# A change to a kernel

A Trainium2 kernel in raw Bass. Each change is traced through the code before it is run; then its result is given, and at the end why.

## The inputs

From the reference program:

~~~python
kernel_name = 'mk_gnn_resnorm_d4_gnn_r64_0a89d3'
~~~

The reference program's inputs, by name, type and shape:

~~~text
x: float32 [100000, 48]
src: int32 [25000]
dst: int32 [25000]
edge_attr_40: float32 [25000, 40]
edge_attr_48: float32 [25000, 48]
edge_weight: float32 [25000]
node_type_119: int32 [100000]
node_vec: float32 [100000]
L0_gnn_eps: float32 [1]
L1_gnn_W: float32 [48, 48]
L1_gnn_b: float32 [48]
L2_gnn_W: float32 [48, 48]
L2_gnn_b: float32 [48]
L3_gnn_W1: float32 [48, 40]
L3_gnn_b1: float32 [48]
L3_gnn_W2: float32 [48, 48]
L3_gnn_b2: float32 [48]
L3_gnn_emb: float32 [119, 32]
L3_gnn_adaptW: float32 [32, 32]
L3_gnn_gamma: float32 [48]
L3_gnn_beta: float32 [48]
~~~

## The kernel

This version passes the check below. Parts that the changes do not touch are left out, as marked.

~~~python
from contextlib import ExitStack, contextmanager
import concourse.bass as bass
from concourse import mybir
P = 128
D = 48
N = 100000
CN = 784
NP = P * CN
E = 25000
CE = 196
EP = P * CE
R = 28
H = 14
NBLK = CE // R
DBLK = CN // R
PER = DBLK // NBLK
XW = 52
YW = D + 1
RW = 99
DIS, PLACE = D + 49, D + 50
A_DIM = 40
EW = 91
Z = 120
G = 32
EPS = 1e-5
SORT_C = 256
REC_PAIRS, SRC_PAIRS, LAST_PAIRS = 6, (2, 3, 4, 5), 4
SORT_P = EP // SORT_C
GROUPS = -(-CE // 8)
EARLY = {12: 0, 13: 1}
MESSAGES = {2 * (c - 1) if c < 13 else GROUPS: c for c in range(2, 14)}
AT_START = {0: 2, 1: 3, 2: 4, 3: 5, 4: 6, 5: 7, 8: 11}
AT_END = {5: 8, 6: 9, 7: 10, 8: 12, 9: 13}
FIRST = ((0, 16), (16, R))
PIECES = ((0, 7), (7, 7)) + tuple((c * H, H) for c in range(1, CE // H))
SKIP = float(1 << 20)
HALF_NODES = NP // 2
UP, DOWN = 256 - HALF_NODES, 65536 + 256 + HALF_NODES - 1
# ... lines 39 to 43 left out
    def __init__(self, sem, step=1):
        self.sem, self.step, self.n, self.turn = sem, step, 0, 0
    def add(self):
        self.n += self.step
        return self.step
    def up(self, times=1):
        self.n += self.step * times
        return self.now()
    def now(self):
        return self.turn + self.n
def sort_turns():
    now, turns = 0, []
    for m in range(1, 16):
        if m > 8:
            turns.append(now)
            now = (now + 1 + m - 8) % 2
            turns.append(now)
            now = (now + 1) % 2
        now = (now + min(m, 8)) % 2
    return turns, now
@contextmanager
def loop(eng, times, per):
    with eng.Fori(0, times) as i:
        before = {c: c.n for c in per}
        for c, k in per.items():
            c.turn = i * (k * c.step)
        yield i
        for c, k in per.items():
            assert c.n - before[c] == k * c.step, (c.sem, c.n - before[c], k * c.step)
            c.turn = 0
    for c, k in per.items():
        c.n = before[c] + times * k * c.step
def bass_gnn(nc, A, OUT):
    ALU, ACT, X = mybir.AluOpType, mybir.ActivationFunctionType, mybir.AxisListType.X
    ctx = ExitStack()
    with ctx:
        def sb(name, shape, dt=F32):
            return ctx.enter_context(nc.sbuf_tensor(name, shape, dt))
        def sem(name):
            return ctx.enter_context(nc.semaphore(name))
        def dram(name, shape, dt=F32):
            return nc.dram_tensor(name, shape, dt, kind="Internal").ap()
        XA = dram("xa_table", [NP, XW])
# ... lines 87 to 89 left out
        REC = dram("edge_records", [EP, RW])
        RECB = dram("records_by_src", [EP, RW])
        H2 = dram("h2_by_src", [EP, D])
        SRC_D = dram("src_by_dst", [EP + 2], I32)
        DST_D = dram("dst_by_dst", [EP + 2], I32)
        EW_D = dram("ew_by_dst", [EP])
        EA48_D = dram("ea48_by_dst", [EP, D])
        EA40_D = dram("ea40_by_dst", [A_DIM, CE, P])
        ZT = dram("types_of_src", [CE, P], BF16)
        SRT = dram("sorted_src", [P * SORT_C + 2], I32)
        def blk(table, k, w=D):
            return table.rearrange("(p c) d -> p c d", p=P)[:, bass.ds(k * R, R), 0:w]
        MG = sb("MG", [P, 1 + CE, D])
        M = MG[:, 1:1 + CE, :]
        XD = sb("XD", [P, CE, XW])
        XS = XD[:, :, 0:D]
        GX = sb("GX", [P, CE, RW - D])
# ... lines 107 to 128 left out
        pre = sb("pre", [P, CE])
        suf = sb("suf", [P, CE])
        end = sb("end", [P, CE])
# ... lines 132 to 136 left out
        t0 = sb("t0", [P, CE])
# ... lines 138 to 154 left out
        c2e = sb("c2e", [P, 1])
# ... lines 156 to 166 left out
        su = sub[:, :, :].rearrange("p h w -> p (h w)")[:, 0:R * D].rearrange("p (c d) -> p c d", d=D)
# ... lines 168 to 206 left out
        PS = ctx.enter_context(nc.psum_tensor("PS", [P, 8 * 512], F32))
# ... lines 208 to 212 left out
        t0P = psS[:, 0:CE]
        rbcP, gammaP, betaP = (psS[:, CE + k * D:CE + (k + 1) * D] for k in range(3))
        carryP = psG[:, 384 - D:384]
        W = D * (H + 1)
        maskC, maskT = (PS[:, at:at + W].rearrange("p (d c) -> p d c", d=D) for at in (4 * 512, 0))
        factorP = PS[:, W:W + 2 * R * D].rearrange("p (h c d) -> p h c d", h=2, d=D)
        halfP = PS[:, W:W + H * D].rearrange("p (c d) -> p c d", d=D)
        ROWS = tuple(f"rows{c}" for c in range(CE // H))
        S = {n: sem(n) for n in (
# ... lines 222 to 237 left out
        FROM_DMA = ("look", "g_ld", "g_fill", "g_st", "consts", "edges", "ea48", "xa_ld0", "xa_ld1", "ld0", "ld1",
# ... lines 239 to 241 left out
        def views(*names):
            return [Count(S[n], 16 if n in FROM_DMA else 1) for n in names]
        block = ctx.enter_context(nc.Block())
        @block.sync
        def _(sp):
# ... lines 247 to 262 left out
            for j, name in enumerate(("b2", "gamma", "beta")):
                sp.dma_start(rows[:, j, :], A[name].broadcast_to([P, D])).then_inc(consts.sem, consts.add())
            sp.dma_start(c2e[:, :], A["eps"].broadcast_to([P, 1])).then_inc(consts.sem, consts.add())
            def sort_edges():
                g_ld, g_sorted, g_rows, g_ea, g_st = views("g_ld", "g_sorted", "g_rows", "g_ea", "g_st")
# ... lines 268 to 293 left out
            def load_edges(src, dst, weight, ea):
                n, m = edges.n, ea48.n
                for to, of in ((srcI[:, :], src[1:EP + 1]), (dstI[:, :], dst[1:EP + 1]),
                               (t0[:, :].bitcast(I32), dst[2:EP + 2]), (cnt[:, :].bitcast(I32), dst[0:EP]),
                               (ew, weight)):
                    sp.dma_start(to, of.rearrange("(p c) -> p c", p=P)).then_inc(edges.sem, edges.add())
                sp.dma_start(M, ea.rearrange("(p c) d -> p c d", p=P)).then_inc(ea48.sem, ea48.add())
                sp.dma_start(vb[0:SORT_P, :].bitcast(I32), src[1:EP + 1].rearrange("(p c) -> p c", p=SORT_P)
                             ).then_inc(S["srt_in"], 16)
                edges.n, ea48.n = n, m
# ... lines 304 to 314 left out
            def xa_load(h, k):
                sp.dma_start(din[:, h, :], blk(A["xaux"], k, XW).rearrange("p c d -> p (c d)")
                    ).then_inc(xld[h].sem, xld[h].add())
            def xa_store(h, k):
                sp.wait_ge(col_ready.sem, col_ready.up())
                sp.dma_start(blk(XA, k, XW).rearrange("p c d -> p (c d)"), din[:, h, :]
                    ).then_inc(st[h].sem, st[h].add())
# ... lines 322 to 335 left out
            def load(h, k, table, w):
                sp.wait_ge(in_free.sem, in_free.up())
                sp.dma_start(din[:, h, 0:R * w], blk(table, k, w).rearrange("p c d -> p (c d)")
                    ).then_inc(ld[h].sem, ld[h].add())
            def store(h, k, tables):
                sp.wait_ge(out_ready.sem, out_ready.up())
                for buf, table in tables:
                    sp.dma_start(blk(table, k, buf.shape[3]), buf[:, h, :, :]).then_inc(st[h].sem, st[h].add())
# ... lines 344 to 395 left out
            def scattered():
                for h in range(2):
                    sp.wait_ge(sc[h].sem, sc[h].up(CE))
# ... lines 399 to 402 left out
        def _(pool):
# ... lines 404 to 409 left out
            def gather_turn(table, w, of, c, **skip):
                h = c % 2
                pool.wait_ge(ring_free.sem, ring_free.up())
                for t in range(H):
                    pool.indirect_dma_start(
                        ring[:, h, t, 0:w], None, table,
                        bass.IndirectOffsetOnAxis(ap=of[:, c * H + t:c * H + t + 1], axis=0), **skip
                            ).then_inc(fill[h].sem, fill[h].add())
            rows, xs_free = views(*ROWS), views("xs_free")[0]
            def gather_in_place(table, w, of, free=None):
                for c in range(CE // H):
                    if free:
                        pool.wait_ge(free.sem, free.up())
                    for t in range(c * H, c * H + H):
                        pool.indirect_dma_start(
                            XD[:, t, 0:w], None, table, bass.IndirectOffsetOnAxis(ap=of[:, t:t + 1], axis=0)
                                ).then_inc(rows[c].sem, rows[c].add())
            def gather(table, w, of, first=0, **skip):
                for c in range(first, CE // H):
                    gather_turn(table, w, of, c, **skip)
                for h in range(2):
                    pool.wait_ge(fill[h].sem, fill[h].now())
            rb_st, (ring_read,) = views("rb_st0", "rb_st1"), views("ring_read")
            def ring_used(h):
                pool.wait_ge(ring_read.sem, ring_read.up())
                pool.wait_ge(rb_st[h].sem, rb_st[h].up())
            def gather_records(of):
                for c in range(CE // H):
                    if c >= 2:
                        ring_used(c % 2)
                    gather_turn(REC, RW, of, c)
            def gather_h2(of):
                filled, (h2_free,) = views("h2_fill0", "h2_fill1", "h2_fill2", "h2_fill3"), views("h2_free")
                for c in range(CE // H):
                    pool.wait_ge(h2_free.sem, h2_free.up())
                    for t in range(H):
                        pool.indirect_dma_start(
                            ring4[:, c % 4, t, :], None, H2,
                            bass.IndirectOffsetOnAxis(ap=of[:, c * H + t:c * H + t + 1], axis=0),
                            bounds_check=last_edge, oob_is_err=False
                                ).then_inc(filled[c % 4].sem, filled[c % 4].add())
            def scatter(table, rows_of=stage, halved=False):
                for c in range(CE // H):
                    h = c % 2
                    pool.wait_ge(rows_ready.sem, rows_ready.up())
                    for t in range(H):
                        if halved and c == 0 and t == H // 2:
                            pool.wait_ge(rows_ready.sem, rows_ready.up())
                        pool.indirect_dma_start(
                            table, bass.IndirectOffsetOnAxis(ap=put[:, c * H + t:c * H + t + 1], axis=0),
                            rows_of[:, h, t, :], None, bounds_check=last_row, oob_is_err=False
                                ).then_inc(sc[h].sem, sc[h].add())
            def scattered():
                for h in range(2):
                    pool.wait_ge(sc[h].sem, sc[h].now())
            def sort_edges():
                g_own, g_fill, g_free = views("g_pool", "g_fill", "g_free")
                pool.wait_ge(S["g_places"], 1)
                with loop(pool, CE // H, {g_own: 1, g_fill: H, g_free: 1}) as c:
                    nc.gpsimd.tensor_copy(idx[:, 0, :], srcI[:, bass.ds(c * H, H)]).then_inc(g_own.sem, g_own.add())
                    pool.wait_ge(g_own.sem, g_own.now())
                    pool.sem_inc(S["pool_turns"], 1)
                    for t in range(H):
                        pool.indirect_dma_start(
                            ring[:, 0, t, 0:EW], None, A["erec"],
                            bass.IndirectOffsetOnAxis(ap=idx[:, 0, t:t + 1], axis=0)).then_inc(g_fill.sem, g_fill.add())
                    pool.wait_ge(g_fill.sem, g_fill.now())
                    pool.sem_inc(S["g_rows"], 1)
# ... lines 478 to 506 left out
        def _(act):
# ... lines 508 to 512 left out
            def stage_free(h):
                if staged[h]:
                    act.wait_ge(sc[h].sem, sc[h].up(H))
                staged[h] += 1
# ... lines 517 to 520 left out
            def before(c, h, to=maskT):
                nc.scalar.activation(terms[:, h, :, 0:1],
                                     MG[:, bass.ds(c * H, 1), :].rearrange("p c d -> p d c"), ACT.Copy
                                     ).then_inc(spread.sem, spread.add())
                nc.scalar.activation(to[:, :, 1:H + 1],
                                     cont[:, bass.ds(c * H, H)].unsqueeze(1).broadcast_to([P, D, H]),
                                     ACT.Copy).then_inc(spread.sem, spread.add())
            def give_back(c, h):
                act.wait_ge(scanned.sem, scanned.up())
                nc.scalar.activation(M[:, bass.ds(c * H, H), :],
                                     sums[:, h, :, 1:H + 1].rearrange("p d c -> p c d"), ACT.Copy
                                     ).then_inc(returned.sem, returned.add())
                act.wait_ge(returned.sem, returned.now())
            def squares(units):
                for h, u in units:
                    act.wait_ge(centered.sem, centered.up())
                    nc.scalar.activation(sq[:, h, :, :], u, ACT.Square).then_inc(S["squared"], 1)
            def roots(units, scale=1.0 / D):
                for h, u in units:
                    act.wait_ge(var_ready.sem, var_ready.up())
                    nc.scalar.activation(std[:, h, :], var[:, h, :], ACT.Sqrt, bias=lneps[:, 0:1],
                                         scale=scale).then_inc(S["std_ready"], 1)
            def norm(units, scale=1.0 / D):
                squares(units)
                roots(units, scale)
            def evacuate(groups=range(4), tall=96):
                for g in groups:
                    w = 256 if g == 3 else 512
                    act.wait_ge(trans.sem, trans.up())
                    nc.scalar.activation(hT[0:tall, g % 2, 0:w], psT[g % 2][0:tall, 0:w], ACT.Copy
                                         ).then_inc(S["hT_ready"], 1)
            def to_stage(of, i, halves=(0, 1)):
                if 0 in halves:
                    act.wait_ge(rows_new.sem, rows_new.up())
                for h in halves:
                    stage_free(h)
                    nc.scalar.activation(stage[:, h, :, :], of[:, bass.ds((2 * i + h) * H, H), :], ACT.Copy
                                         ).then_inc(S["rows_ready"], 1)
            def function(of, what=ACT.Sqrt):
                act.wait_ge(ask.sem, ask.up())
                nc.scalar.activation(of, of, what).then_inc(S["act_done"], 1)
            pair = [(0, du[:, 0, :, :]), (1, du[:, 1, :, :])]
            xld = views("xa_ld0", "xa_ld1")
            def degrees(k):
                for h in range(2):
                    act.wait_ge(xld[h].sem, xld[h].up())
                    rows_of, cols = din[:, h, :].rearrange("p (c w) -> p c w", w=XW), bass.ds((k + h) * R, R)
                    nc.scalar.activation(rows_of[:, :, D + 2], cum[:, cols], ACT.Copy).then_inc(own.sem, own.add())
                    nc.scalar.activation(rows_of[:, :, D + 3], deg[:, cols], ACT.Copy).then_inc(own.sem, own.add())
                    act.wait_ge(own.sem, own.now())
                    act.sem_inc(S["col_ready"], 1)
# ... lines 572 to 592 left out
            def to_stage1(c):
                if c % 2 == 0:
                    act.wait_ge(rows_new.sem, rows_new.up())
                h, cols = c % 2, bass.ds(c * H, H)
                stage_free(h)
                nc.scalar.activation(stage1[:, h, :, 0:D], XS[:, cols, :], ACT.Copy).then_inc(own.sem, own.add())
                nc.scalar.activation(stage1[:, h, :, D], XD[:, cols, D + 3], ACT.Copy).then_inc(own.sem, own.add())
                act.wait_ge(own.sem, own.now())
                act.sem_inc(S["rows_ready"], 1)
# ... lines 602 to 644 left out
            def update():
                evacuate()
                norm(pair[:1])
            evacuate()
            for h, (a, b) in enumerate(FIRST):
# ... lines 650 to 655 left out
                stage_free(h)
                nc.scalar.activation(stage[:, h, :, :], XS[:, h * H:(h + 1) * H, :], ACT.Copy).then_inc(S["rows_ready"], 1)
            for i in range(1, 4):
                update()
# ... lines 660 to 684 left out
            def dense_pair():
                squares(pair)
                for h in range(2):
                    act.wait_ge(var_ready.sem, var_ready.up())
                    nc.scalar.activation(std[:, h, :], var[:, h, :], ACT.Sqrt, bias=lneps[:, 0:1], scale=1.0 / D
                                         ).then_inc(own.sem, own.add())
                    nc.scalar.activation(std2[:, h, :], var[:, h, :], ACT.Sqrt, bias=eps2[:, 0:1],
                                         scale=(1.0 + EPS) / D).then_inc(own.sem, own.add())
                    act.wait_ge(own.sem, own.now())
                    act.sem_inc(S["std_ready"], 1)
                norm(pair)
            def records(c, h):
                cols = bass.ds(c * H, H)
                act.wait_ge(fill[h].sem, fill[h].up(H))
                act.dma_start(by_src[:, cols, :], ring[:, h, :, :]).then_inc(rb_st[h].sem, rb_st[h].add())
                nc.scalar.activation(nv[:, cols], ring[:, h, :, 2 * D], ACT.Copy).then_inc(own.sem, own.add())
                nc.scalar.activation(put4[:, cols], ring[:, h, :, PLACE], ACT.Copy).then_inc(own.sem, own.add())
                act.wait_ge(own.sem, own.now())
                act.sem_inc(S["ring_free"], 1)
                before(c, h)
                give_back(c, h)
# ... lines 706 to 715 left out
            def refill(h):
                nc.scalar.activation(ring4[:, h, :, :], rows[:, 0, :].unsqueeze(1).broadcast_to([P, H, D]), ACT.Copy
                                     ).then_inc(own.sem, own.add())
                act.wait_ge(own.sem, own.now())
            def load_back(c, h):
                act.dma_start(back[:, h, :, :], by_src[:, bass.ds(c * H, H), :]).then_inc(rb_ld[h].sem, rb_ld[h].add())
            h2_rows = H2.rearrange("(p c) d -> p c d", p=P)
            for h in range(2):
# ... lines 724 to 778 left out
        def _(pe):
            T = nc.tensor
# ... lines 781 to 784 left out
            def flip():
                pe.wait_ge(ask.sem, ask.up())
                T.transpose(psG[0:D + 1, 0:P], tail[:, :], ident[:, :]).then_inc(S["pe_done"], 1)
            def flip_back(at):
                pe.wait_ge(ask.sem, ask.up())
                T.transpose(psG[:, P:P + D + 1], shT[:, at:at + P], ident[0:D + 1, 0:D + 1]).then_inc(S["pe_done"], 1)
            def product(blocks, weights, w=D, parts=False):
                tall = D + w
                def turn(k):
                    rows_of, h = blocks[k // 4]
                    g = k % 4
                    if g == 0 and h is not None:
                        pe.wait_ge(ld[h].sem, ld[h].up())
                    for j in range(2 if g == 3 else 4):
                        at = 2 * (4 * g + j) * w
                        last = T.transpose(psT[g % 2][0:tall, j * P:(j + 1) * P], rows_of[:, at:at + tall], ident[:, :])
                    last.then_inc(S["trans"], 1)
# ... lines 802 to 846 left out
            def count_edges(g, start, stop):
                pe.wait_ge(hot.sem, hot.up())
                if g == 0:
                    pe.wait_ge(lane_hot.sem, lane_hot.up())
                for c in range(2):
                    last = T.matmul((psA, psB)[c][:, 0:CN // 2], ohp[:, lane_hot.n % 2, g, :],
                                    ohc[:, g, c * (CN // 2):(c + 1) * (CN // 2)],
                                    start=start, stop=stop, skip_group_check=True)
                last.then_inc(S["counted"], 1)
# ... lines 856 to 882 left out
            def hidden(k):
                pe.wait_ge(mld[k % 3].sem, mld[k % 3].up(2))
                pe.sem_inc(S["pe_turns"], 1)
                T.matmul(psA[0:2 * D, :], wm1[:, :], eaT[k % 3], start=True, stop=True).then_inc(S["mlp_t"], 1)
# ... lines 887 to 908 left out
            def products(weights, parts=False):
                for i in range(NBLK):
                    pe.wait_ge(h_ready.sem, h_ready.up())
                    product([(su_rows, None)], weights, D, parts and i == 0)
# ... lines 913 to 924 left out
        def _(dve):
            V = nc.vector
            own, = views("dve")
            def one(instruction):
                instruction.then_inc(own.sem, own.add())
                dve.wait_ge(own.sem, own.now())
            def along(t, w=D):
                return t.unsqueeze(2).broadcast_to([P, t.shape[1], w])
            def down(t, n=R):
                return t.unsqueeze(1).broadcast_to([P, n, t.shape[1]])
            act_done, pe_done = views("act_done", "pe_done")
# ... lines 936 to 939 left out
            def ask_act():
                dve.sem_inc(S["ask_act"], 1)
                dve.wait_ge(act_done.sem, act_done.up())
            def ask_pe():
                dve.sem_inc(S["ask_pe"], 1)
                dve.wait_ge(pe_done.sem, pe_done.up())
# ... lines 946 to 967 left out
            V.tensor_copy(key[:, :], dstI[:, :]).then_inc(own.sem, own.add())
            one(V.tensor_copy(keyn[:, :], t0[:, :].bitcast(I32)))
            one(V.tensor_tensor(end[:, :], key[:, :], keyn[:, :], ALU.is_gt))
            one(V.tensor_reduce(carry[:, 0:1], end[:, :], X, ALU.add))
            one(V.tensor_copy(tail[:, :], carry[:, 0:1].broadcast_to([P, D + 1])))
            ask_pe()
# ... lines 974 to 978 left out
                def one(instruction):
                    instruction.then_inc(own.sem, own.add())
                    dve.wait_ge(own.sem, own.now())
# ... lines 982 to 1002 left out
                def compare(d):
                    (lo, hi), (a, b) = ([v[:, :].rearrange("p (b two d) -> p b two d", two=2, d=d)[:, :, j, :]
                                         for j in range(2)] for v in now)
                    V.tensor_tensor(a, lo, hi, ALU.min).then_inc(own.sem, own.add())
                    one(V.tensor_tensor(b, lo, hi, ALU.max))
                    now.reverse()
                def turned():
                    answered()
                    one(V.tensor_copy(now[1][:, :], psT[0][:, 0:SORT_C]))
                    now.reverse()
                def negate(m):
                    v = now[0][:, :].rearrange("p (b two d) -> p b two d", two=2, d=1 << m)[:, :, 1, :]
                    one(V.tensor_scalar(v, v, -1.0, None, ALU.mult))
# ... lines 1016 to 1047 left out
                def ask():
                    dve.sem_inc(S["g_ask"], 1)
                def answered():
                    dve.wait_ge(g_turned.sem, g_turned.up())
# ... lines 1052 to 1074 left out
            def flipped(to, column):
                one(V.tensor_copy(tail[:, :], column.broadcast_to([P, D + 1])))
                ask_pe()
                one(V.tensor_copy(to[:, :], psG[0:D + 1, 0:P]))
            def order(key, after, before):
                V.tensor_tensor(end[:, :], key, after, ALU.not_equal).then_inc(own.sem, own.add())
                one(V.tensor_tensor(cont[:, :], key, before, ALU.is_equal))
                V.tensor_scalar(carry[:, 0:1], end[:, CE - 1:CE], -1.0, 1.0, ALU.mult, ALU.add
                    ).then_inc(own.sem, own.add())
                one(V.tensor_scalar(pre[:, :], key, key[:, 0:1], cont[:, 0:1], ALU.is_equal, ALU.mult))
                one(V.tensor_scalar(suf[:, :], key, key[:, CE - 1:CE], carry[:, 0:1], ALU.is_equal, ALU.mult))
                flipped(fullT, pre[:, CE - 1:CE])
            def writers(node):
                one(V.tensor_scalar(t0[:, :], end[:, :], -SKIP, SKIP, ALU.mult, ALU.add))
                one(V.tensor_tensor(t0[:, :], t0[:, :], node, ALU.add))
                one(V.tensor_copy(put[:, :], t0[:, :]))
                dve.sem_inc(S["idx_ready"], 1)
            dve.wait_ge(S["edges"], 16 * 5)
            V.tensor_copy(key[:, :], dstI[:, :]).then_inc(own.sem, own.add())
            V.tensor_copy(keyn[:, :], t0[:, :].bitcast(I32)).then_inc(own.sem, own.add())
            one(V.tensor_copy(nv[:, :], cnt[:, :].bitcast(I32)))
            order(key[:, :], keyn[:, :], nv[:, :])
            flipped(restT, suf[:, 0:1])
            writers(key[:, :])
            one(V.tensor_copy(colf, srcI[:, :]))
# ... lines 1100 to 1112 left out
            for i in range(CE // R):
                for t in range(R):
                    g = t % 4
                    dve.wait_ge(counted.sem, counted.up())
                    V.tensor_scalar(ohc[:, g, :], iota[:, :], colf[:, bass.ds(i * R + t, 1)], None, ALU.is_equal
                                    ).then_inc(S["hot"], 1)
            dve.wait_ge(counted.sem, counted.up(4))
# ... lines 1120 to 1141 left out
            def scan(h, by):
                part = slice(h * D * (H + 1), (h + 1) * D * (H + 1))
                return V.tensor_tensor_scan(sums_row[:, part], by[:, :, :].rearrange("p d c -> p (d c)"),
                                            terms_row[:, part], 0.0, ALU.mult, ALU.add)
            def summed(h, parts=3, by=maskT):
                dve.wait_ge(spread.sem, spread.up(parts))
                scan(h, by).then_inc(scanned.sem, scanned.add())
            dve.wait_ge(S["srt_in"], 32)
            def ask():
                dve.sem_inc(S["ask_pe"], 1)
            def answered():
                dve.wait_ge(pe_done.sem, pe_done.up())
            ordering = sort(own, ask, answered, pos2)
            def sort_to_turn():
                for step in ordering:
                    if step == "turn":
                        break
            dve.wait_ge(S["ea48"], 16)
            for i in range(2 * NBLK):
                dve.wait_ge(rows_in[i].sem, rows_in[i].up(H))
                cols = bass.ds(i * H, H)
                V.tensor_tensor(terms[:, 0, :, 1:H + 1].rearrange("p d c -> p c d"), M[:, cols, :], XS[:, cols, :],
                                ALU.add
                                ).then_inc(own.sem, own.add())
                V.tensor_copy(maskC[:, :, 1:H + 1], cont[:, cols].unsqueeze(1).broadcast_to([P, D, H])
                              ).then_inc(own.sem, own.add())
                V.tensor_copy(zs[:, cols], XD[:, cols, D + 1].bitcast(I32)).then_inc(own.sem, own.add())
                one(V.tensor_copy(terms[:, 0, :, 0:1], MG[:, bass.ds(i * H, 1), :].rearrange("p c d -> p d c")))
                one(V.tensor_scalar(terms[:, 0, :, 1:H + 1], terms[:, 0, :, 1:H + 1], 0.0, None, ALU.max))
                one(scan(0, maskC))
# ... lines 1172 to 1180 left out
            def counts(of):
                one(V.tensor_tensor_scan(cnt[:, :], cont[:, :], of, 0.0, ALU.mult, ALU.add))
            def carries(with_counts, last=M[:, CE - 1, :]):
# ... lines 1184 to 1192 left out
                one(V.tensor_copy(carry[:, :], psG[:, P:P + D + 1]))
                one(V.tensor_copy(shift, carry[:, 0:D]))
                if with_counts:
                    one(V.scalar_tensor_tensor(cnt[:, :], pre[:, :], carry[:, D:D + 1], cnt[:, :], ALU.mult, ALU.add))
            def carried(cols, mask=pre, n=R, work=su):
                one(V.tensor_tensor(work[:, :, :], along(mask[:, cols]), down(shift), ALU.mult))
                one(V.tensor_tensor(M[:, cols, :], M[:, cols, :], work[:, :, :], ALU.add))
            mean, inverse, shift = muP, srsP, carryP
            def norm(units, factor=None, free=False, stores=False, keep=None):
                for h, x, u, out in units:
                    V.tensor_reduce(mean[:, h, :], x, X, ALU.add).then_inc(own.sem, own.add())
                dve.wait_ge(own.sem, own.now())
                for h, x, u, out in units:
                    V.scalar_tensor_tensor(u, along(mean[:, h, :]), -1.0 / D, x, ALU.mult, ALU.add
                                           ).then_inc(S["centered"], 1)
                for h, x, u, out in units:
                    dve.wait_ge(squared.sem, squared.up())
                    if free:
                        dve.sem_inc(S["in_free"], 1)
                    V.tensor_reduce(var[:, h, :], sq[:, h, :, :], X, ALU.add).then_inc(S["var_ready"], 1)
                for h, x, u, out in units:
                    dve.wait_ge(std_ready.sem, std_ready.up())
                    V.reciprocal(inverse[:, h, :], std[:, h, :]).then_inc(own.sem, own.add())
                    if keep:
                        V.tensor_copy(keep(h), var[:, h, :]).then_inc(own.sem, own.add())
                dve.wait_ge(own.sem, own.now())
                for h, x, u, out in units:
                    if stores:
                        dve.wait_ge(st[h].sem, st[h].now())
                    if factor is None:
                        V.tensor_tensor(out, u, along(inverse[:, h, :]), ALU.mult).then_inc(own.sem, own.add())
                    else:
                        V.scalar_tensor_tensor(out, u, factor, along(inverse[:, h, :]), ALU.mult, ALU.mult
                                               ).then_inc(own.sem, own.add())
                dve.wait_ge(own.sem, own.now())
            NORM1, NORM2 = 3, 6
            DU = [du[:, h, :, :] for h in range(2)]
            DO = [do[:, h, :, :] for h in range(2)]
            pair = [(h, DU[h], DU[h], DO[h]) for h in range(2)]
            def wide(h, w):
                return din[:, h, 0:R * w].rearrange("p (c w) -> p c w", w=w)[:, :, 0:D]
            ask_pe()
            one(V.tensor_copy(ztb[:, :, :], psT[0][0:CE // 2, 0:2 * P].rearrange("c (a p) -> c a p", a=2)))
            dve.sem_inc(S["zt_ready"], 1)
            one(V.memset(t0[:, :], 1.0))
            counts(t0[:, :])
            carries(True)
            one(V.scalar_tensor_tensor(c2s[:, :], c2e[:, :], 1.0 / D, c2e[:, :], ALU.mult, ALU.mult))
            for i in range(NBLK):
                for q in range(PER // 2):
                    for h in range(2):
                        dve.wait_ge(ld[h].sem, ld[h].up())
                    norm([(h, wide(h, XW), DU[h], do1[:, h, :, 0:D]) for h in range(2)], factor=c2e[:, 0:1], free=True,
                         stores=True)
                    for h in range(2):
                        V.tensor_copy(do1[:, h, :, D], deg[:, bass.ds((PER * i + 2 * q + h) * R, R)]
                                      ).then_inc(own.sem, own.add())
                    dve.wait_ge(own.sem, own.now())
                    for h in range(2):
                        st[h].n += 32
                    dve.sem_inc(S["out_ready"], 2)
            for i in range(0, NBLK, 2):
                units = []
                for h in range(min(2, NBLK - i)):
                    cols, work = bass.ds((i + h) * R, R), (su, DU[1])[h]
                    carried(cols, work=work)
                    for c in (2 * (i + h), 2 * (i + h) + 1):
                        dve.wait_ge(rows_in[c].sem, rows_in[c].up(H))
                    one(V.scalar_tensor_tensor(work[:, :, :], XS[:, cols, :], c2e[:, 0:1], M[:, cols, :],
                                               ALU.mult, ALU.add))
                    units.append((h, work[:, :, :], work[:, :, :], XS[:, cols, :]))
                norm(units)
                dve.sem_inc(S["rows_new"], len(units))
            def taken(h, x):
                for g in range(4):
                    n = 4 if g == 3 else 8
                    dve.wait_ge(mm.sem, mm.up())
                    V.scalar_tensor_tensor(DU[h][:, 8 * g:8 * g + n, :],
                                           psO[(4 * h + g) % 5][:, 0:n * D].rearrange("p (c d) -> p c d", d=D), 0.0,
                                           x(g, n), ALU.max, ALU.add).then_inc(mm_used.sem, mm_used.add())
            ring_read, = views("ring_read")
            def messages(h):
                dve.wait_ge(fill[h].sem, fill[h].up(H))
                V.tensor_tensor(terms[:, h, :, 1:H + 1].rearrange("p d c -> p c d"), ring[:, h, :, 0:D],
                                along(ring[:, h, :, D]), ALU.mult).then_inc(ring_read.sem, ring_read.add())
                dve.wait_ge(ring_read.sem, ring_read.now())
                dve.sem_inc(S["ring_free"], 1)
                summed(h, 2, mask)
            dve.wait_ge(S["srt_st"], 16 * 2)
            for i in range(NBLK):
                for q in range(PER // 2):
                    for h in range(2):
                        dve.wait_ge(ld[h].sem, ld[h].up())
                        taken(h, lambda g, n: wide(h, YW)[:, 8 * g:8 * g + n, :])
                        dve.wait_ge(mm_used.sem, mm_used.now())
                        dve.sem_inc(S["in_free"], 1)
                    norm(pair, stores=True)
                    for h in range(2):
                        st[h].n += 16
                    dve.sem_inc(S["out_ready"], 2)
                    if 2 * i + q in EARLY:
                        messages(EARLY[2 * i + q] % 2)
            for h in range(2):
                dve.wait_ge(st[h].sem, st[h].now())
            V.tensor_copy(zd[:, :], XD[:, :, D + 1].bitcast(I32)).then_inc(own.sem, own.add())
            V.tensor_copy(nv[:, :], XD[:, :, D]).then_inc(own.sem, own.add())
            V.memset(h1T, 1.0).then_inc(own.sem, own.add())
            V.memset(hT[96:98, :, :], 1.0).then_inc(own.sem, own.add())
            one(V.tensor_scalar(t0[:, :], ew[:, :], 6.0, 0.5, ALU.is_lt, ALU.mult))
            one(V.tensor_scalar(t1[:, :], ew[:, :], 0.0, 6.0, ALU.max, ALU.min))
            one(V.tensor_scalar(t1[:, :], t1[:, :], -3.14159265358979 / 6, 3.14159265358979 / 2, ALU.mult, ALU.add))
            ask_act()
            one(V.scalar_tensor_tensor(t1[:, :], t1[:, :], 1.0, t0[:, :], ALU.add, ALU.mult))
            one(V.tensor_tensor(t1[:, :], t1[:, :], nv[:, :], ALU.mult))
            one(V.tensor_scalar(t0[:, :], cnt[:, :], 1.0, None, ALU.max))
            ask_act()
            one(V.reciprocal(t0[:, :], t0[:, :]))
            dve.sem_inc(S["mlp_free"], 3)
            dve.sem_inc(S["z_free"], 2)
# ... lines 1312 to 1314 left out
            def one_hots(k):
                n = min(8, CE - 8 * k) * P
                dve.wait_ge(z_ld[k % 2].sem, z_ld[k % 2].up())
                one(V.tensor_scalar(zT[:, k % 2, 0:n], zb[k % 2][:, 0:n], zcol[0:Z, 0:1], None, ALU.is_equal))
                dve.sem_inc(S["hots"], 1)
                dve.sem_inc(S["z_free"], 1)
            def factors(k):
# ... lines 1322 to 1335 left out
                for a in range(n // 4):
                    V.tensor_tensor(gsum[:, a, :, :], gate[:, a, :, :], along(lg[:, 4 * a:4 * a + 4]), ALU.add
                                    ).then_inc(own.sem, own.add())
                dve.wait_ge(own.sem, own.now())
                dve.sem_inc(S["mlp_used"], 1)
                cols = slice(8 * k, 8 * k + n)
                one(V.tensor_tensor(GX[:, cols, 0:D], gsum[:, 0:n // 4, :, :].rearrange("p a c d -> p (a c) d"),
                                    along(t1[:, cols]), ALU.mult))
            one_hots(0)
            for k in range(GROUPS):
                factors(k)
            V.tensor_copy(GX[:, :, D], nv[:, :]).then_inc(own.sem, own.add())
            V.tensor_copy(GX[:, :, PLACE - D], XD[:, :, D + 2]).then_inc(own.sem, own.add())
            one(V.tensor_copy(GX[:, :, DIS - D], XD[:, :, D + 3]))
            dve.sem_inc(S["rec_ready"], 1)
            one(V.tensor_copy(t0P, t0[:, :]))
            messages(MESSAGES[GROUPS] % 2)
            dve.wait_ge(returned.sem, returned.now() + 2 * NBLK - 1)
            carries(False, sums[:, 1, :, H])
            dve.sem_inc(S["srt_ready"], 1)
            for a, b in FIRST:
                part = su[:, a:b, :]
                one(V.tensor_tensor(part, along(pre[:, a:b]), down(shift, b - a), ALU.mult))
                one(V.tensor_tensor(part, M[:, a:b, :], part, ALU.add))
                one(V.tensor_tensor(part, part, along(t0P[:, a:b]), ALU.mult))
                dve.sem_inc(S["h_ready"], 1)
            for n, (a, b) in enumerate(FIRST):
                for g in (2 * n, 2 * n + 1):
                    cols = slice(8 * g, min(8 * g + 8, R))
                    dve.wait_ge(mm.sem, mm.up())
                    V.scalar_tensor_tensor(DU[0][:, cols, :],
                                           psO[g][:, 0:(cols.stop - cols.start) * D].rearrange("p (c d) -> p c d", d=D),
                                           0.0, XS[:, cols, :], ALU.max, ALU.add).then_inc(mm_used.sem, mm_used.add())
                dve.wait_ge(mm_used.sem, mm_used.now())
                u = du[:, 0, a:b, :]
                one(V.tensor_reduce(mean[:, 0, a:b], u, X, ALU.add))
                V.scalar_tensor_tensor(u, along(mean[:, 0, a:b]), -1.0 / D, u, ALU.mult, ALU.add
                                       ).then_inc(S["centered"], 1)
                dve.wait_ge(squared.sem, squared.up())
                V.tensor_reduce(var[:, 0, a:b], sq[:, 0, a:b, :], X, ALU.add).then_inc(S["var_ready"], 1)
                dve.wait_ge(std_ready.sem, std_ready.up())
                one(V.reciprocal(inverse[:, 0, a:b], std[:, 0, a:b]))
                one(V.tensor_tensor(XS[:, a:b, :], u, along(inverse[:, 0, a:b]), ALU.mult))
                dve.sem_inc(S["rows_new"], 1)
            dve.wait_ge(returned.sem, returned.up(2 * NBLK))
            for i in range(1, NBLK):
                cols = bass.ds(i * R, R)
                carried(cols)
                one(V.tensor_tensor(su[:, :, :], M[:, cols, :], along(t0P[:, cols]), ALU.mult))
                dve.sem_inc(S["h_ready"], 1)
                taken(0, lambda g, n: XS[:, bass.ds(i * R + 8 * g, n), :])
                dve.wait_ge(mm_used.sem, mm_used.now())
                norm([(0, DU[0], DU[0], XS[:, cols, :])])
                dve.sem_inc(S["rows_new"], 1)
            one(V.tensor_tensor(M, XS[:, :, :], along(end[:, :]), ALU.mult))
            one(V.tensor_scalar(t0[:, :], end[:, :], -1.0, 1.0, ALU.mult, ALU.add))
            for f in range(D):
                V.tensor_tensor_scan(M[:, ::-1, f], t0[:, ::-1], M[:, ::-1, f], 0.0, ALU.mult, ALU.add
                    ).then_inc(own.sem, own.add())
            dve.wait_ge(own.sem, own.now())
            V.memset(shT[:, P:P + 1], 0.0).then_inc(own.sem, own.add())
            one(V.tensor_copy(tail[:, 0:D], M[:, 0, :]))
            ask_pe()
            one(V.tensor_copy(tailT[:, :], psG[0:D + 1, 0:P]))
            one(V.tensor_tensor_scan(shT[:, 0:P][:, ::-1], restT[:, ::-1], tailT[:, ::-1], 0.0, ALU.mult, ALU.add))
            ask_pe()
            one(V.tensor_copy(carryP, psG[:, P:P + D]))
            for i in range(NBLK):
                carried(bass.ds(i * R, R), suf)
                dve.sem_inc(S["rec_ready"], 1)
            dve.wait_ge(S["srt_ld"], 16 * 3)
            one(V.tensor_scalar(dstI[:, :], zs[:, :].bitcast(I32), 0x7FFF, None, ALU.bitwise_and))
            dve.sem_inc(S["idx_ready"], 1)
            for t in (zs[:, :].bitcast(I32), dstS[:, :], cnt[:, :].bitcast(I32)):
                V.tensor_scalar(t, t, 15, None, ALU.logical_shift_right).then_inc(own.sem, own.add())
            dve.wait_ge(own.sem, own.now())
            V.tensor_copy(zs[:, :], zs[:, :].bitcast(I32)).then_inc(own.sem, own.add())
            V.tensor_copy(keyn[:, :], dstS[:, :]).then_inc(own.sem, own.add())
            one(V.tensor_copy(nv[:, :], cnt[:, :].bitcast(I32)))
            order(zs[:, :], keyn[:, :], nv[:, :])
            one(V.tensor_scalar(keyn[:, :], zs[:, :], -2.0, float(DOWN + UP), ALU.mult, ALU.add))
            one(V.scalar_tensor_tensor(keyn[:, :], zs[:, :], 65536.0, keyn[:, :], ALU.is_ge, ALU.mult))
            one(V.scalar_tensor_tensor(key[:, :], zs[:, :], -float(UP), keyn[:, :], ALU.add, ALU.add))
            one(V.tensor_copy(srcI[:, :], key[:, :]))
            for n in ("sc0", "sc1"):
                dve.wait_ge(S[n], 16 * CE)
            writers(key[:, :])
            one(V.memset(t0[:, :], 1.0))
            counts(t0[:, :])
            V.memset(maskT[:, :, 0:1], 0.0).then_inc(own.sem, own.add())
            V.tensor_copy(rbcP, rbc[:, :]).then_inc(own.sem, own.add())
            V.tensor_copy(gammaP, rows[:, 1, :]).then_inc(own.sem, own.add())
            one(V.tensor_copy(betaP, rows[:, 2, :]))
            dve.sem_inc(S["by_src"], 1)
            def dense_pair():
                for h in range(2):
                    dve.wait_ge(ld[h].sem, ld[h].up())
                    V.tensor_tensor(DU[h], wide(h, D), down(rbcP), ALU.add).then_inc(S["centered"], 1)
                for h in range(2):
                    dve.wait_ge(squared.sem, squared.up())
                    dve.sem_inc(S["in_free"], 1)
                    V.tensor_reduce(var[:, h, :], sq[:, h, :, :], X, ALU.add).then_inc(S["var_ready"], 1)
                for h in range(2):
                    dve.wait_ge(std_ready.sem, std_ready.up())
                    V.reciprocal(srsP[:, h, :], std[:, h, :]).then_inc(own.sem, own.add())
                    V.reciprocal(sr2[:, h, :], std2[:, h, :]).then_inc(own.sem, own.add())
                dve.wait_ge(own.sem, own.now())
                for h in range(2):
                    V.tensor_tensor(DU[h], DU[h], along(srsP[:, h, :]), ALU.mult).then_inc(own.sem, own.add())
                    one(V.tensor_tensor(sr2[:, h, :], sr2[:, h, :], std[:, h, :], ALU.mult))
                for h in range(2):
                    V.tensor_tensor(factorP[:, h, :, :], along(sr2[:, h, :]), down(gammaP), ALU.mult
                                    ).then_inc(own.sem, own.add())
                dve.wait_ge(own.sem, own.now())
                for h in range(2):
                    V.scalar_tensor_tensor(DU[h], factorP[:, h, :, :], 1.0, DU[h], ALU.add, ALU.mult).then_inc(own.sem, own.add())
                dve.wait_ge(own.sem, own.now())
                for h in range(2):
                    V.tensor_tensor(DU[h], DU[h], down(betaP), ALU.add).then_inc(own.sem, own.add())
                dve.wait_ge(own.sem, own.now())
                norm(pair, stores=True)
# ... lines 1457 to 1459 left out
            def records(h):
                dve.wait_ge(fill[h].sem, fill[h].up(H))
                V.tensor_tensor(terms[:, h, :, 1:H + 1].rearrange("p d c -> p c d"), ring[:, h, :, 0:D],
                                along(ring[:, h, :, DIS]), ALU.mult).then_inc(S["ring_read"], 1)
                dve.wait_ge(S["ring_read"], ring_read.up())
                summed(h, 2)
            pair_turn = {ld[0]: 1, ld[1]: 1, st[0]: 1, st[1]: 1, squared: 4, std_ready: 4}
            PAIR = 4 + 4 + 2 + 2 + 2 + NORM2
# ... lines 1468 to 1476 left out
            carries(True)
            one(V.tensor_copy(t0[:, :], cnt[:, :]))
            ask_act()
            one(V.reciprocal(t0P, t0[:, :]))
            for i in range(NBLK):
                cols = bass.ds(i * R, R)
                carried(cols)
                one(V.tensor_tensor(su[:, :, :], M[:, cols, :], along(t0P[:, cols]), ALU.mult))
                dve.sem_inc(S["h_ready"], 1)
                for g in range(4):
                    n = 4 if g == 3 else 8
                    dve.wait_ge(mm.sem, mm.up())
                    V.tensor_scalar(M[:, bass.ds(i * R + 8 * g, n), :],
                                    psO[g][:, 0:n * D].rearrange("p (c d) -> p c d", d=D), 0.0, None, ALU.max
                                    ).then_inc(mm_used.sem, mm_used.add())
# ... lines 1492 to 1500 left out
            one(V.tensor_copy(carry[:, :], psG[:, P:P + D + 1]))
            one(V.scalar_tensor_tensor(cnt[:, :], pre[:, :], carry[:, D:D + 1], cnt[:, :], ALU.mult, ALU.add))
            one(V.tensor_scalar(t0[:, :], cnt[:, :], 1e-8, None, ALU.max))
            one(V.reciprocal(t0[:, :], t0[:, :]))
            one(V.tensor_tensor(pre[:, :], pre[:, :], t0[:, :], ALU.mult))
            for i in range(NBLK):
                cols = bass.ds(i * R, R)
                for c in (2 * i, 2 * i + 1):
                    dve.wait_ge(rows_in[c].sem, rows_in[c].up(H))
                one(V.tensor_tensor(DU[0], XS[:, cols, :], M[:, cols, :], ALU.add))
                norm([(0, DU[0], DU[0], XS[:, cols, :])])
                if i in SRC_PAIRS:
                    dense_pair()
            one(V.memset(maskT[:, :, 0:1], 0.0))
            rb_ld, filled = views("rb_ld0", "rb_ld1"), views("h2_fill0", "h2_fill1", "h2_fill2", "h2_fill3")
            def terms_of(c, h):
# ... lines 1517 to 1521 left out
                one(V.tensor_reduce(muP[:, h, 0:H], u, X, ALU.add))
                V.scalar_tensor_tensor(u, along(muP[:, h, 0:H]), -1.0 / D, u, ALU.mult, ALU.add
                                       ).then_inc(S["centered"], 1)
                dve.wait_ge(squared.sem, squared.up())
# ... lines 1526 to 1528 left out
                one(V.reciprocal(srsP[:, h, 0:H], std[:, h, 0:H]))
                one(V.tensor_tensor(terms[:, h, :, 1:H + 1].rearrange("p d c -> p c d"), u, along(srsP[:, h, 0:H]),
                                    ALU.mult))
                summed(h, 2)
# ... lines 1533 to 1538 left out
            for i in range(NBLK - LAST_PAIRS):
                if i == NBLK - LAST_PAIRS - 1:
                    one(V.tensor_tensor(M[:, 0:H, :], M[:, 0:H, :], along(t0[:, 0:H]), ALU.mult))
                    one(V.tensor_tensor(M[:, 0:H, :], M[:, 0:H, :], XS[:, 0:H, :], ALU.add))
                for h in range(2):
                    terms_of(2 * (i + LAST_PAIRS) + h, h)
            carries(False, sums[:, 1, :, H])
            def norm_half(out, half):
                H = half.shape[1]
                one(V.tensor_reduce(mu[:, 0, 0:H], half, X, ALU.add))
                V.scalar_tensor_tensor(half, along(mu[:, 0, 0:H]), -1.0 / D, half, ALU.mult, ALU.add
                                       ).then_inc(S["centered"], 1)
                dve.wait_ge(squared.sem, squared.up())
                V.tensor_reduce(var[:, 0, 0:H], sq[:, 0, 0:H, :], X, ALU.add).then_inc(S["var_ready"], 1)
                dve.wait_ge(std_ready.sem, std_ready.up())
                one(V.reciprocal(srs[:, 0, 0:H], std[:, 0, 0:H]))
                one(V.tensor_tensor(out, half, along(srs[:, 0, 0:H]), ALU.mult))
            for at, n in PIECES:
                cols, half = slice(at, at + n), halfP[:, 0:n, :]
                one(V.tensor_tensor(half, along(pre[:, cols]), down(carry[:, 0:D], n), ALU.mult))
                if at < H:
                    one(V.tensor_tensor(half, M[:, cols, :], half, ALU.add))
                else:
                    if at == H:
                        dve.wait_ge(returned.sem, returned.up(2 * NBLK))
                    one(V.tensor_tensor(M[:, cols, :], M[:, cols, :], along(t0[:, cols]), ALU.mult))
                    one(V.tensor_tensor(half, M[:, cols, :], half, ALU.add))
                    one(V.tensor_tensor(half, half, XS[:, cols, :], ALU.add))
                norm_half(half, half)
                one(V.tensor_tensor(half, half, down(rows[:, 1, :], n), ALU.mult))
                one(V.tensor_tensor(half, half, down(rows[:, 2, :], n), ALU.add))
                one(V.tensor_tensor(half, half, XS[:, cols, :], ALU.add))
                norm_half(XS[:, cols, :], half)
                dve.sem_inc(S["rows_new"], 1)
def kernel(**inputs):
# ... lines 1574 to 1579 left out
    def padded(a, rows, width):
        out = np.zeros((rows, width), a.dtype)
        out[:a.shape[0], :a.shape[1]] = a
        return out
    def edges(a):
        return np.concatenate([[-1], a, np.full(EP - E, NP - 1), [-1]]).astype(np.int32)
    def twice(w, b):
        out = np.zeros((97, 96), f32)
        out[0:D, 0:D] = w.T
        out[D:96, D:96] = w.T
        out[96, 0:D] = b
        out[96, D:96] = b
        return out
# ... lines 1593 to 1608 left out
    arrays = {
# ... lines 1610 to 1615 left out
        "iota": np.tile(np.arange(CN, dtype=np.int16), (P, 1)),
        "iotaz": np.tile(np.arange(Z), (P, 1)).astype(ml_dtypes.bfloat16),
# ... lines 1618 to 1628 left out
    aps = {k: nc.dram_tensor(f"in_{k}", a.shape, mybir.dt.from_np(a.dtype), kind="ExternalInput").ap()
           for k, a in arrays.items()}
    out = nc.dram_tensor("out", [NP, D], F32, kind="ExternalOutput").ap()
# ... lines 1632 to 1635 left out
~~~

## The check

Each version is built for the chip and then run in the instruction-level simulator with its race detector on. The run must end, and the outputs must be finite and agree with the reference within bounds. A version can fail by a data race, a semaphore race, a deadlock, NaN or inf, wrong values, a read of memory that it has not written, or a refusal by the build. The simulator fills memory that was never written with NaN and refuses most reads of bytes that still belong to an earlier tile.

## Change 1, to the kernel above

~~~diff
--- before.py
+++ after.py
@@ -1254,12 +1254,12 @@
             for i in range(0, NBLK, 2):
                 units = []
                 for h in range(min(2, NBLK - i)):
-                    cols, work = bass.ds((i + h) * R, R), (su, DU[1])[h]
-                    carried(cols, work=work)
+                    cols, work, part = bass.ds((i + h) * R, R), (su, DU[1])[h], factorP[:, h, :, :]
+                    one(V.tensor_tensor(part, along(pre[:, cols]), down(shift), ALU.mult))
                     for c in (2 * (i + h), 2 * (i + h) + 1):
                         dve.wait_ge(rows_in[c].sem, rows_in[c].up(H))
-                    one(V.scalar_tensor_tensor(work[:, :, :], XS[:, cols, :], c2e[:, 0:1], M[:, cols, :],
-                                               ALU.mult, ALU.add))
+                    one(V.scalar_tensor_tensor(part, XS[:, cols, :], c2e[:, 0:1], part, ALU.mult, ALU.add))
+                    one(V.tensor_tensor(work[:, :, :], part, M[:, cols, :], ALU.add))
                     units.append((h, work[:, :, :], work[:, :, :], XS[:, cols, :]))
                 norm(units)
                 dve.sem_inc(S["rows_new"], len(units))
@@ -1387,10 +1387,11 @@
                 dve.wait_ge(mm_used.sem, mm_used.now())
                 norm([(0, DU[0], DU[0], XS[:, cols, :])])
                 dve.sem_inc(S["rows_new"], 1)
-            one(V.tensor_tensor(M, XS[:, :, :], along(end[:, :]), ALU.mult))
-            one(V.tensor_scalar(t0[:, :], end[:, :], -1.0, 1.0, ALU.mult, ALU.add))
+            one(V.tensor_copy(t0P, end[:, :]))
+            one(V.tensor_tensor(M, XS[:, :, :], along(t0P), ALU.mult))
+            one(V.tensor_scalar(t0P, end[:, :], -1.0, 1.0, ALU.mult, ALU.add))
             for f in range(D):
-                V.tensor_tensor_scan(M[:, ::-1, f], t0[:, ::-1], M[:, ::-1, f], 0.0, ALU.mult, ALU.add
+                V.tensor_tensor_scan(M[:, ::-1, f], t0P[:, ::-1], M[:, ::-1, f], 0.0, ALU.mult, ALU.add
                     ).then_inc(own.sem, own.add())
             dve.wait_ge(own.sem, own.now())
             V.memset(shT[:, P:P + 1], 0.0).then_inc(own.sem, own.add())
@@ -1401,7 +1402,7 @@
             ask_pe()
             one(V.tensor_copy(carryP, psG[:, P:P + D]))
             for i in range(NBLK):
-                carried(bass.ds(i * R, R), suf)
+                carried(bass.ds(i * R, R), suf, work=factorP[:, i % 2, :, :])
                 dve.sem_inc(S["rec_ready"], 1)
             dve.wait_ge(S["srt_ld"], 16 * 3)
             one(V.tensor_scalar(dstI[:, :], zs[:, :].bitcast(I32), 0x7FFF, None, ALU.bitwise_and))
~~~

### Trace

1. The diff, hunk by hunk.
   - Hunk 1a: in the `range(0, NBLK, 2)` loop, the carry product goes to `part = factorP[:, h, :, :]` (PSUM) instead of `work`. M no longer receives the carry. The `c2e` multiply-add goes in place on `part`, and a third instruction adds `M[:, cols, :]` into `work`.
   - Hunk 2a: `end` is copied into `t0P` (PSUM, in `psS`), and M = XS * t0P.
   - Hunk 2b: `1 - end` goes to `t0P` instead of `t0`, and 48 reversed scans read it.
   - Hunk 3: `carried(..., suf)` uses `factorP[:, i % 2, :, :]` as work instead of `su`.

2. Place of factorP. W = 48 * 15 = 720 columns. `factorP` is PS columns 720 to 720 + 2*28*48 = 3408. Half 0 is 720..2064 (banks 1 to 4) and half 1 is 2064..3408 (banks 4 to 6). Shape per half is [P, 28, 48], equal to `work`. The lines that place `psS` and `psG` are left out. `carryP = psG[:, 336:384]`; if psG is bank 6 (from 3072), carryP is 3408..3456 and starts exactly where factorP ends. That matches the choice of `384 - D`, though the placing line is not shown.

3. Hunk 1a, legality. `tensor_tensor(part, along(pre), down(shift))` has one PSUM input, carryP. `scalar_tensor_tensor(part, XS, c2e, part)` has one, part. `tensor_tensor(work, part, M)` has one. The Trainium skill's PSUM page allows VectorE at most one PSUM tensor input and 4-byte writes; everything here is fp32. The in-place form has equal input and output patterns.

4. Hunk 1a, trips. i=0: h=0 uses cols 0..27, part half 0, work su; h=1 uses cols 28..55, half 1, DU[1]. i=2 reuses both halves after `norm(units)`; each earlier use was closed by `one`. i=6: `min(2, 1)` = 1, so half 0 only. Each instruction is in `one`, three per unit, and the old code also had three (two in `carried`, one after). The wait on `rows_in[c]` still stands before the XS read. Arithmetic: pre*shift + c2e*XS + M, the same sum in another association.

5. Does something later need M with the carry added? After this loop layer 2 refills M: ACT `give_back` writes M[c*H..] from `sums`. `before(c)` reads `MG[:, c*H]`, which is M[c*H-1], written by the previous layer-2 `give_back`; for c=0 it is MG row 0, outside M. `carries(False, sums[:, 1, :, H])` takes its last row from sums. The FIRST pieces read M[:, a:b] only after the wait on `returned`. So the uncarried layer-1 M is overwritten before any printed read.

6. Who else touches banks 1 to 6 during hunk 1a? PE `product` waits `ld[h]` before transposing into psT. Could those loads arrive early, since `in_free` was already given? They read a 49-wide table; `to_stage1` puts D values and column D+3 into 49-wide rows, whose scatter reaches arbitrary nodes. `to_stage1` waits on `rows_new`, whose first seven counts this DVE loop raises, so a correct load must follow the whole scatter; SP has `scattered()` for that. The call site is left out. PE sort turns and the `ztb` request are read out by DVE from psT[0] after `pe_done`, before this point. The printed loop contains no sort step.

7. ACT in the same window: `squares` and `roots` read su, DU and var; `to_stage1` reads XD. `maskT` (columns 0..719, sharing bank 1) is the default target of `before`, but the layer-2 `messages` scan with `mask` instead. Any `maskC` content (2048..2767) from layer 1 was consumed by `one(scan(0, maskC))`. No live bytes are overwritten.

8. Hunk 2, is t0P dead? Its last layer-2 read is `along(t0P[:, cols])` inside `one` at i=6. Its next use is `one(V.reciprocal(t0P, t0[:, :]))`, a fresh write. So overwriting it with `end`, then with 1-end, loses nothing. The product into M is in `one` before the second t0P write.

9. Hunk 2, the t0 side. The old line left 1-end in `t0`. Does anything read it afterwards? Next `writers(key)` writes `t0` from `end` before reading it, then `memset(t0, 1.0)` follows. No reader is left stranded.

10. Hunk 2, scan operands: t0P reversed in PSUM, M reversed in SBUF, output M. One PSUM input, fp32, width 196 on both sides. The 48 scans touch separate f columns and only read t0P; the joint wait on `own.now()` follows. M in place per f is as before. Collision in the psS bank: t0P already coexisted with PE writes to psO[0..3] and psT in layer 2, so it lies apart from those. PE `flip` into psG comes only after `ask_pe()`, behind that wait.

11. Hunk 3. `tensor_tensor(work, along(suf), down(shift))` reads carryP, one PSUM input; then M + work is also one. i=0 uses half 0, i=1 half 1, and i=6 half 0, each finished by `one`. The flip_back result `psG[:, P:P+D]` may lie under factorP half 1, but it was copied to carryP beforehand in `one`. By step 2's geometry carryP survives all seven trips.

12. Hunk 3, other engines. ACT `records` calls `before`, whose default target maskT shares bank 1. It first waits `fill[h]` for gathers from REC. Those gathers need all records stored, and records are released by this loop's seven `rec_ready` increments, each after `one`; the index also needs the write of `dstI` and `idx_ready`, later in DVE order. PE `products` waits `h_ready`, raised much later. ACT evacuations of layer 2 preceded `mm`, which DVE has already waited on. Remaining ACT work includes staging from XS and storing the records.

13. Semaphore counts: hunk 2 adds one `own` increment outside any `Fori`, with its expected value raised by the same `Count`. Hunks 1a and 3 leave their counts level. No `ask`, `rows_new` or `rec_ready` number changes, so no cross-engine pairing moves.

14. Weighing. No fault was reached in the printed lines. The riskiest new access is the factorP write in hunk 1a, over banks that PE transposes and matmuls use. It is closed by `act.wait_ge(rows_new.sem, rows_new.up())` in `to_stage1` ahead of the scatter that the next loads must follow, with the SP call site unseen. The second risk is carryP next to factorP, closed by 720 + 2688 = 3408 if psG is bank 6. The forecast is a pass.

Verdict before the run: it passes the check (chance of passing: 82 in 100).

### Result

The version failed with a data race.

~~~text
PsumBankConflict: PSUM bank conflict (core 0): PE WRITE(PS) and the earlier DVE READ(PS) both use PSUM bank 1, partitions 0-31, and nothing orders them: the earlier instruction is DVE instruction #831 and engine PE is only synchronized with DVE instructions through #828.
Prior Instruction I-12183 : DVE TensorTensor wait:S[dve]>=575 out=[dt.float32@sub_set:[[1440, 128], [1, 1344]]] in=[dt.float32@PS_set+720:[[4096, 128], [1, 1344]], dt.float32@MG_set+48:[[9456, 128], [1, 1344]]] op=AluOpType.add  update:S[dve]++1
Current Instruction I-8029 :  PE Matmult out=[dt.float32@PS_set+512:[[4096, 97], [1, 128]]] in=[dt.float32@ident_set:[[128, 128], [1, 128]], dt.float32@din_set+392:[[2912, 128], [1, 97]]] start_tensor_calc=True stop_tensor_calc=True is_transpose=True tile_size=(128, 128) tile_position=(0, 0) 
~~~

## Trying a fix

The PE transpose writes `PS_set+512`, 97 rows tall, from `din_set+392`. With `tall = D + w`, w is 49 (`YW`), and 392 = 2 * 4 * 49 gives g = 1, j = 0: `psT[1]`, bank 1, in the first blocks of the next dense loop. DVE #831 is the new add into `work` for i = 0, h = 0. It reads half 0 of `factorP`, columns 720 to 2063, which reach into bank 1. PE knows DVE only through #828, so, against step 6, this product does not wait for `rows_new`; likely its load follows only the first loop's stores. The line that takes `factorP[:, h, :, :]` set it off. A repair must keep the scratch out of both `psT` banks. Half 1 covers columns 2064 to 3407, banks 4 to 6. One half is enough, because each unit ends in `one` before the next begins. Making PE wait would instead hold back its early transposes.

~~~diff
--- before.py
+++ after.py
@@ -1255,5 +1255,5 @@
                 units = []
                 for h in range(min(2, NBLK - i)):
-                    cols, work, part = bass.ds((i + h) * R, R), (su, DU[1])[h], factorP[:, h, :, :]
+                    cols, work, part = bass.ds((i + h) * R, R), (su, DU[1])[h], factorP[:, 1, :, :]
                     one(V.tensor_tensor(part, along(pre[:, cols]), down(shift), ALU.mult))
                     for c in (2 * (i + h), 2 * (i + h) + 1):
~~~

Banks 0 and 1 are no longer touched by this loop's scratch, so the early transposes meet nothing. PE's matmuls need `hT_ready` from `evacuate`, which likely follows ACT's squares for these edge rows and therefore the last read of `part`. No count or buffer size changes. The main risk is a left-out line that lets PE or ACT reach banks 4 to 6 sooner; another is that hunk 3, which still uses half 0, hides a similar conflict. Chance of passing: 77 in 100.

The patched version passed the check.

The pass confirms that moving `part` to half 1 removes the reported conflict; the patched version was not run on a chip. It is a cure: nothing is waited on longer, and all of the change stays except the alternation of halves in this loop. "A repair must keep the scratch out" is too strong: making PE wait for this loop's last read of `part` would also do. That banks 4 to 6 are free of early PE writes rests on left-out lines. No run tested hunk 3 alone.

## Why change 1 failed

The rule, from the Trainium skill's PSUM page, is that two engines must not access one bank and quadrant at once, even at different bytes. Before the change the large operands of this loop lay in `su` and `DU[1]`, in SBUF, where PE's early transposes could not meet them. The printed guard in `product` is only `pe.wait_ge(ld[h].sem, ld[h].up())`, behind a load that waits on `in_free`, raised in the earlier dense loop. The call sites of that load are left out, so what lets it start so early is inferred; the message shows only that nothing orders the pair. On a chip the page gives `PSUM_COLLISION` and mostly wrong read data whenever the two overlap in time; not run there.

The trace in hindsight. Step 6 went wrong: "a correct load must follow the whole scatter". It assumed an SP wait from `scattered()` ahead of the 49-wide loads. `EARLY = {12: 0, 13: 1}` hinted at overlap: the first messages enter the 14-turn DVE dense loop only at turns 12 and 13, so its earlier loads are not plainly behind the scatter.

Step 7 closed with "No live bytes are overwritten", a byte test where the bank decides; the failing pair has disjoint bytes. Once PE is counted, even the byte claim fails: the same `product` at g=1, j=1 writes columns 640 to 767, which overlap half 0 from 720. Step 14 made step 6's unproved order its closing line.

Step 2's interval arithmetic holds, though bank 6 for `psG` remained conditional. The trace named no second fault. The `t0P` scans and the `factorP` work in the suffix `carried` loop remain in the patched version, which passed the check.

To carry over. When scratch moves from SBUF to PSUM, list every access by another engine to each bank and quadrant it spans, and find what orders the two, even for disjoint columns. For a PE pass that prefetches, start from the semaphores that release its load rather than from where DVE later consumes its result.
